# A change to a kernel

A Trainium2 kernel in raw Bass. Each change is traced through the code before it is run; then its result is given, and at the end why.

## The inputs

The reference program's inputs, by name, type and shape:

~~~text
L0_attn_x: float32 [8, 256, 128]
L0_attn_Wq: float32 [512, 128]
L0_attn_Wk: float32 [512, 128]
L0_attn_Wv: float32 [1024, 128]
L0_attn_Wg: float32 [1024, 128]
L0_attn_Wo: float32 [128, 1024]
L0_attn_gn_weight: float32 [1024]
L0_attn_gn_bias: float32 [1024]
L0_ffn_ln1_g: float32 [128]
L0_ffn_ln1_b: float32 [128]
L0_ffn_w_qkv: float32 [128, 384]
L0_ffn_b_qkv: float32 [384]
L0_ffn_w_o: float32 [128, 128]
L0_ffn_b_o: float32 [128]
L0_ffn_ln2_g: float32 [128]
L0_ffn_ln2_b: float32 [128]
L0_ffn_gate_w: float32 [128, 8]
L0_ffn_gate_b: float32 [8]
L0_ffn_W1: float32 [8, 128, 512]
L0_ffn_b1: float32 [8, 512]
L0_ffn_W2: float32 [8, 512, 128]
L0_ffn_b2: float32 [8, 128]
~~~

## The kernel

This version passes the check below. Parts that the changes do not touch are left out, as marked.

~~~python
from contextlib import ExitStack
import numpy as np
import concourse.bass as bass
from concourse import mybir
F32 = mybir.dt.float32
F32R = mybir.dt.float32r
U32 = mybir.dt.uint32
ALU = mybir.AluOpType
ACT = mybir.ActivationFunctionType
AX = mybir.AxisListType
P = 128
SEQ = 256
D = 128
CT = 4
CH = CT * P
CB = CH // SEQ
EPS = 1e-5
HA, DK = 16, 8
GA = 4
E, FT = 8, 4
HR, DR = 8, 64
AUG = 24
class Signal:
    def __init__(self, sem, per):
        self.sem, self.per = sem, per
    def __call__(self, n, k):
        return n * self.per + k
def constants(NT):
    inv = (1.0 / np.float32(10000.0) ** (np.arange(0, DR, 2, dtype=np.float32) / np.float32(DR))).astype(np.float32)
# ... lines 30 to 36 stand in the diff
    for h in range(HR):
        rel = np.arange(P)[None, :] - s
        diag = np.where(rel >= 0, gamma[h] ** np.maximum(rel, 0), 0.0)
        dec[:, h, 0:P] = diag
        dec[:, h, P:2 * P] = gamma[h] ** (rel + P)
        dec[:, h, 2 * P:] = diag
    dec *= DR ** -0.5
    mask = np.zeros((P, 2), np.float32)
    for j in range(4):
        mask[32 * j + 16:32 * j + 24, 0] = -1.0
        mask[32 * j + 8:32 * j + 16, 1] = -1.0
    return {
        "c_ident": np.eye(P, dtype=np.float32), "c_cos": cos, "c_sin": sin,
# ... lines 50 to 55 stand in the diff
    NT = NTOK // P
    NCH = NTOK // CH
    ctx = ExitStack()
    scope = [ctx]
    with ctx:
        def sb(name, shape, dt=F32):
            return scope[0].enter_context(nc.sbuf_tensor(name, shape, dt))
# ... lines 63 to 84 stand in the diff
        sin = sb("sin", [P, SEQ])
# ... lines 86 to 93 stand in the diff
        mhalf = sb("mhalf", [P, CT])
        B1, GNW, GNB, G1, L1B, G2, L2B = 0, 32, 40, 48, 49, 50, 51
# ... lines 96 to 106 left out
        hT = sb("hT", [P, CH])
# ... lines 108 to 117 left out
        x1 = sb("x1", [P, CT, D])
        st2 = sb("st2", [P, CT, 6])
# ... lines 120 to 126 stand in the diff
        tif = sb("tif", [P, CT, 2])
        dv = sb("dv", [P, CT])
        ev = sb("ev", [P, CT])
# ... lines 130 to 132 left out
        ew_a = sb("ew_a", [P, CT, E])
# ... lines 134 to 140 stand in the diff
        scope[0] = ctx
        zT = sb("zT", [P, SEQ])
# ... lines 143 to 147 left out
        vr = sb("vr", [P, 2, 2, HR * P])
        sgT = sb("sgT", [P, 2, HR, SEQ])
# ... lines 150 to 153 left out
        oh = sb("oh", [P, 2, 2, P])
# ... lines 155 to 172 stand in the diff
        r.update({k: sg("r_" + k, v) for k, v in dict(
            zTp=1, zT=1, qkp=8, rab=16, rot=8, vp=4, vr=4, gp=4, th=4, sgT=4, scp=8, sc=8, op=8, ost=16, omv=16,
            chain=8, ors=8, shift=8, oh=16, ohTp=8, on=8, yT=8, wop=1, x_done=1).items()})
        stored = ctx.enter_context(nc.semaphore("stored"))
# ... lines 177 to 184 stand in the diff
            eng.pre(e, n0, 0)
            eng.turn(e, n0 - 1, -1, False, True, False)
            eng.steps(e, n0, 0, False, True)
            eng.turn(e, n0, 0, True, True, False)
            with e.Fori(1, NCH - 1) as c:
                eng.steps(e, c + n0, c, True, True)
                eng.turn(e, c + n0, c, True, True, True)
# ... lines 192 to 198 stand in the diff
        def filler(first, on, do):
            piece = first
            def fill(many):
                nonlocal piece
                for _ in range(many if on else 0):
# ... lines 204 to 219 stand in the diff
            eng.steps(e, NCH - 1, range(2 * HR + LAG), True, False)
            for p in OUT:
                eng.piece(e, 2 * NCH - 1, NCH - 1, 1, p)
# ... lines 223 to 231 left out
        def wait_earlier(e, sig, n, k):
            count = sig(n, k)
            if not (isinstance(count, int) and count <= 0):
# ... lines 235 to 265 stand in the diff
            with e.Fori(0, NCH) as c:
                e.wait_ge(f["x_done"].sem, f["x_done"](c + NCH, 1))
                e.dma_start(out_tok[:, bass.ds(c * CT, CT), :], x_sb[:, bass.ds(c * CT, CT), :]).then_inc(stored, 16)
            e.wait_ge(stored, 16 * NCH)
        class PoolFfn:
# ... lines 271 to 298 left out
                    e.wait_ge(f["stat2"].sem, f["stat2"](n, 8))
# ... lines 300 to 303 left out
                    e.tensor_tensor(r2[:], ln_t[:, 5, :], mhalf[:], ALU.pow).then_inc(f["rstd2"].sem, 1)
                fill(PIECES - REST - 3)
            @staticmethod
            def piece(e, n, c, piece):
                if not finishes(piece):
                    return
                x = piece // 4 - 1
                e.wait_ge(f["tmp"].sem, f["tmp"](n, x + 1))
                before = f["acc"] if x else f["acc0"]
                e.wait_ge(before.sem, before(n, x or 1))
                e.sem_inc(passed)
                xc = x_flat[:, bass.ds(c * CH, CH)]
                e.tensor_tensor(xc, xc, tmp[:, x % 2, :], ALU.add).then_inc((f["acc"] if x < E - 1 else f["x_done"]).sem, 1)
            @staticmethod
# ... lines 318 to 323 stand in the diff
                if ahead:
# ... lines 325 to 327 left out
            def experts(e, n, c):
                for piece in range(PIECES):
                    PoolFfn.piece(e, n, c, piece)
        class PoolRet:
            @staticmethod
            def norm(e, c):
                e.wait_ge(r["stat"].sem, r["stat"](c, 8))
                e.sem_inc(passed)
                e.tensor_scalar(ln_t[:, 0, :], mv[:, :, 1], 1.0, EPS, ALU.mult, ALU.add).then_inc(r["chain_z"].sem, 1)
                e.wait_ge(r["chain_z"].sem, r["chain_z"](c, 1))
# ... lines 338 to 344 stand in the diff
                    e.tensor_tensor((kr if i % 2 else qr)[:, bb, i // 2, :], ra[:, i % 2, :], rb[:, i % 2, :], ALU.add).then_inc(r["rot"].sem, 1)
            @staticmethod
            def steps(e, c, steps, before, after):
# ... lines 348 to 356 left out
                def gate(u):
                    h, bb = u % HR, u // HR % 2
                    e.wait_ge(r["on"].sem, r["on"](2 * c, u + 1))
                    if h == 0:
                        e.wait_ge(r["sgT"].sem, r["sgT"](2 * c, 4 * (u // HR) + 4))
# ... lines 362 to 372 left out
        def _(e):
            e.memset(mhalf[:], -0.5).then_inc(zeroed.sem, 1)
            e.memset(vaug[:], 0.0).then_inc(zeroed.sem, 1)
# ... lines 376 to 385 stand in the diff
            for t in range(CT):
# ... lines 387 to 389 left out
        class DveFfn:
# ... lines 391 to 394 left out
            def rows(e, n, c):
                e.wait_ge(f["stat"].sem, f["stat"](n, 8))
                e.wait_ge(f["rstd"].sem, f["rstd"](n, 1))
                for t in range(CT):
                    e.tensor_scalar(z[:, t, :], x_flat[:, bass.ds((c * CT + t) * D, D)], mv[:, t, 0:1], r12[:, t:t + 1],
# ... lines 400 to 405 stand in the diff
            def weigh(e, n, s):
                bb, g = divmod(s, GA)
# ... lines 408 to 420 left out
            def piece(e, n, piece):
                if not finishes(piece):
                    return
                x = piece // 4 - 1
                e.wait_ge(f["outp"].sem, f["outp"](n, x + 1))
                if x == 0:
                    e.wait_ge(f["ew"].sem, f["ew"](n, 1))
                if x:
                    e.wait_ge(f["acc"].sem, f["acc"](n, max(x - 1, 1)))
                e.tensor_tensor(tmp[:, x % 2, :].rearrange("p (t d) -> p t d", d=D), ps[:, 7, :].rearrange("p (t d) -> p t d", d=D),
                                ew[:, :, x:x + 1].broadcast_to([P, CT, D]), ALU.mult).then_inc(f["tmp"].sem, 1)
# ... lines 432 to 437 stand in the diff
                    bb, g = divmod(s, GA)
                    e.wait_ge(f["mTp"].sem, f["mTp"](n, s + 1))
                    e.tensor_tensor(qm[:, s % 2, :], ps[:, 5, 0:SEQ], qp[:, g, bb * SEQ:(bb + 1) * SEQ].bitcast(F32), ALU.add).then_inc(f["qm"].sem, 1)
# ... lines 441 to 448 left out
                    fill(FILL - 1)
# ... lines 450 to 455 stand in the diff
                def pack(*groups):
                    for i in groups if head else ():
                        e.wait_ge(f["hi"].sem, f["hi"](n + 1, i + 1))
# ... lines 459 to 464 stand in the diff
                    DveFfn.weigh(e, n, 7)
# ... lines 466 to 471 left out
                    e.wait_ge(f["x1p"].sem, f["x1p"](n, 1))
                    e.wait_ge(f["xnb"].sem, f["xnb"](n, 1))
                    e.tensor_tensor(x1c, ps[:, 4, :], xn[:].rearrange("p t d -> p (t d)"), ALU.add).then_inc(f["x1"].sem, 1)
                    e.wait_ge(f["x1"].sem, f["x1"](n, 1))
# ... lines 476 to 479 left out
                    e.wait_ge(f["stat2"].sem, f["stat2"](n, 8))
                    e.wait_ge(f["rstd2"].sem, f["rstd2"](n, 1))
                    for t in range(CT):
                        e.tensor_scalar(o_tm[:, t, :], x1[:, t, :], mv2[:, t, 0:1], r2[:, t:t + 1], ALU.subtract, ALU.mult).then_inc(f["z2"].sem, 1)
# ... lines 484 to 490 left out
                fill(2)
# ... lines 492 to 497 stand in the diff
                    e.wait_ge(f["b2p"].sem, f["b2p"](n, 1))
                    e.wait_ge(f["half"].sem, f["half"](n, 1))
                    e.tensor_tensor(xc, xc, ps[:, 4, :], ALU.add).then_inc(f["acc0"].sem, 1)
# ... lines 501 to 505 left out
                        e.wait_ge(f["tmp"].sem, f["tmp"](n - 1, E))
# ... lines 507 to 509 left out
            def residual(e, n, c):
                for t in range(CT):
# ... lines 512 to 517 stand in the diff
                e.sem_inc(passed)
                for t in range(CT):
                    e.max(top[:, t, :], lg[:, t, :]).then_inc(f["top"].sem, 1)
                e.wait_ge(f["top"].sem, f["top"](n, 4))
                e.tensor_tensor(dv[:], top[:, :, 1], top[:, :, 0], ALU.subtract).then_inc(f["dv"].sem, 1)
                for t in range(CT):
                    e.max_index(tix[:, t, :], top[:, t, :], lg[:, t, :]).then_inc(f["tix"].sem, 1)
                e.wait_ge(f["tix"].sem, f["tix"](n, 4))
                e.tensor_copy(tif[:], tix[:, :, 0:2]).then_inc(f["dv"].sem, 1)
            @staticmethod
            def route(e, n):
                e.wait_ge(f["ev"].sem, f["ev"](n, 1))
                e.tensor_scalar(den[:], ev[:], 2.0, 2.0, ALU.mult, ALU.add).then_inc(f["gw"].sem, 1)
                e.wait_ge(f["gw"].sem, f["gw"](n, 1))
                e.reciprocal(gw1[:], den[:]).then_inc(f["gw"].sem, 1)
                e.wait_ge(f["gw"].sem, f["gw"](n, 2))
                e.tensor_tensor(gw2[:], ev[:], gw1[:], ALU.mult).then_inc(f["gw"].sem, 1)
                e.wait_ge(f["gw"].sem, f["gw"](n, 3))
                e.wait_ge(f["dv"].sem, f["dv"](n, 2))
                for t in range(CT):
                    e.tensor_scalar(ew_a[:, t, :], iota[:], tif[:, t, 0:1], gw1[:, t:t + 1], ALU.is_equal, ALU.mult).then_inc(f["ewab"].sem, 1)
                    e.tensor_scalar(ew_b[:, t, :], iota[:], tif[:, t, 1:2], gw2[:, t:t + 1], ALU.is_equal, ALU.mult).then_inc(f["ewab"].sem, 1)
                e.wait_ge(f["ewab"].sem, f["ewab"](n, 8))
                e.tensor_tensor(ewn[:], ew_a[:], ew_b[:], ALU.add).then_inc(f["ewn"].sem, 1)
            @staticmethod
            def experts(e, n, c):
                for piece in range(PIECES):
                    DveFfn.piece(e, n, piece)
# ... lines 546 to 551 stand in the diff
                e.wait_ge(r["stat"].sem, r["stat"](c, 8))
                e.wait_ge(r["rstd"].sem, r["rstd"](c, 1))
                for t in range(CT):
                    e.tensor_scalar(z[:, t, :], x_flat[:, bass.ds((c * CT + t) * D, D)], mv[:, t, 0:1], r1[:, t:t + 1],
                                    ALU.subtract, ALU.mult).then_inc(r["z"].sem, 1)
            @staticmethod
            def norm(e, c):
# ... lines 559 to 566 stand in the diff
                        e.wait_ge(r["qkp"].sem, r["qkp"](s, i + 1))
                        wait_earlier(e, r["rot"], s, i - 1)
                        e.tensor_tensor(dst[:, i % 2, :], bank[:, k * SEQ:(k + 1) * SEQ], table[:], ALU.mult).then_inc(r["rab"].sem, 1)
                if 13 <= p <= 16:
                    i = p - 13
                    e.wait_ge(r["th"].sem, r["th"](s, i + 1))
                    e.scalar_tensor_tensor(sgT[:, bb, 2 * i:2 * i + 2, :], th[:, i % 2, :].rearrange("p (h t) -> p h t", h=2), 1.0,
                                           bank.rearrange("p (h t) -> p h t", h=2), ALU.add, ALU.mult).then_inc(r["sgT"].sem, 1)
# ... lines 575 to 581 stand in the diff
                    e.wait_ge(r["scp"].sem, r["scp"](2 * c, u + 1))
                    wait_earlier(e, r["op"], 2 * c, u - 1)
                    e.tensor_tensor(sc[:, u % 2, :], ps[:, u % 2, 0:3 * P], decay[:, u % HR, :], ALU.mult).then_inc(r["sc"].sem, 1)
# ... lines 585 to 598 left out
                for u in steps:
# ... lines 600 to 609 left out
                    if u == 5 and after:
# ... lines 611 to 641 stand in the diff
                pass
            @staticmethod
            def evac_out(e, n, s):
                e.wait_ge(f["pv"].sem, f["pv"](n, 2 * s + 2))
                if s >= 2:
# ... lines 647 to 660 stand in the diff
                def grown(u):
# ... lines 662 to 666 left out
                for s in range(8):
                    fill(1)
                    grown(2 * s)
                    if s:
                        ActFfn.evac_out(e, n, s - 1)
# ... lines 672 to 677 stand in the diff
                fill = filler(REST, moe, lambda piece: ActFfn.hidden(e, n - 1, piece))
                def query_key(*groups):
                    for i in groups if head else ():
                        e.wait_ge(f["qkp"].sem, f["qkp"](n + 1, i + 1))
                        if i >= 2:
# ... lines 683 to 688 stand in the diff
                fill(1)
                if tail:
                    e.wait_ge(f["oTp"].sem, f["oTp"](n, 1))
                    e.activation(oT[:], ps[:, 5, :], ACT.Identity).then_inc(f["oT"].sem, 1)
# ... lines 693 to 697 left out
                    e.wait_ge(f["h2Tp"].sem, f["h2Tp"](n, 1))
                    e.activation(h2n[:], ps[:, 5, :], ACT.Identity, scale=vec[:, G2:G2 + 1], bias=vec[:, L2B:L2B + 1]).then_inc(f["h2n"].sem, 1)
                query_key(4)
                fill(1)
                if tail:
                    e.wait_ge(f["dv"].sem, f["dv"](n, 1))
                    e.activation(ev[:], dv[:], ACT.Exp).then_inc(f["ev"].sem, 1)
# ... lines 705 to 711 stand in the diff
                    e.activation(ewT[:], ps[0:E, 5, :], ACT.Identity).then_inc(f["ewT"].sem, 1)
# ... lines 713 to 729 stand in the diff
                    e.activation(vr[:, bb, i // 2, (i % 2) * 512:(i % 2 + 1) * 512], bank, ACT.Identity).then_inc(r["vr"].sem, 1)
                if 13 <= p <= 16:
                    i = p - 13
                    e.wait_ge(r["gp"].sem, r["gp"](s, i + 1))
                    wait_earlier(e, r["sgT"], s, i - 1)
                    e.activation(th[:, i % 2, :], bank, ACT.Tanh, scale=0.5).then_inc(r["th"].sem, 1)
            @staticmethod
            def steps(e, c, steps, before, after):
                def normed(u):
# ... lines 739 to 741 left out
                    for q in range(2):
                        e.activation(oh[:, b, q, :], ps[:, 2 + b, q * P:(q + 1) * P], ACT.Identity, scale=ors[:, b, 1, q:q + 1],
                                     bias=ors[:, b, 2, q:q + 1]).then_inc(r["oh"].sem, 1)
                def affine(u):
# ... lines 746 to 748 left out
                    e.activation(on[:, u % 2, :], ps[:, 4, 0:SEQ], ACT.Identity, scale=vec[:, GNW + h:GNW + h + 1],
                                 bias=vec[:, GNB + h:GNB + h + 1]).then_inc(r["on"].sem, 1)
                for u in steps:
# ... lines 752 to 755 left out
                        affine(u - 3)
# ... lines 757 to 775 stand in the diff
            last.then_inc(sig.sem, 1)
        class PeFfn:
# ... lines 778 to 781 left out
            def scores(e, n, s, pr):
                bb, g = divmod(s, GA)
# ... lines 784 to 811 left out
            def values(e, n, s, pr):
                bb, g = divmod(s, GA)
# ... lines 814 to 826 left out
            def out_t(e, n, s):
# ... lines 828 to 830 left out
                for q in range(2):
# ... lines 832 to 845 stand in the diff
                        if x >= 2:
                            e.wait_ge(f["tmp"].sem, f["tmp"](n, x - 1))
                        else:
                            e.wait_ge(f["ew"].sem, f["ew"](n, 1))
                    for i in range(FT):
                        last = e.matmul(ps[:, 7, k * D:(k + 1) * D], hid[:, (x - 1) % 2, i, k * P:(k + 1) * P], w2[:, x - 1, i, :],
                                        start=(i == 0), stop=(i == FT - 1))
                    if k == 3:
                        last.then_inc(f["outp"].sem, 1)
# ... lines 855 to 885 left out
            def turn(e, n, c, tail, head, moe):
                fill = filler(REST, moe, lambda piece: PeFfn.expert_piece(e, n - 1, piece))
                def query_key(*groups):
                    for i in groups if head else ():
                        if i == 2:
                            e.wait_ge(f["vaug"].sem, f["vaug"](n + 1, 1))
                        if i >= 4:
# ... lines 893 to 898 stand in the diff
                fill(1)
                if tail:
                    PeFfn.out_t(e, n, 7)
# ... lines 902 to 914 stand in the diff
                    last.then_inc(f["x1p"].sem, 1)
# ... lines 916 to 920 left out
                    e.wait_ge(f["z2"].sem, f["z2"](n, 4))
# ... lines 922 to 924 left out
                    e.wait_ge(f["h2n"].sem, f["h2n"](n, 1))
                    for t in range(CT):
                        last = e.matmul(ps[:, 4, t * E:(t + 1) * E], h2n[:, t * P:(t + 1) * P], gate_w[:], start=True, stop=True)
                    last.then_inc(f["lgp"].sem, 1)
# ... lines 929 to 938 left out
                    last.then_inc(f["ewTp"].sem, 1)
# ... lines 940 to 946 stand in the diff
                fill(PIECES - REST - 9)
# ... lines 948 to 970 stand in the diff
                    wait_earlier(e, r["x_done"], s, 0)
                    for h in range(HR):
                        last = e.matmul(ps[:, 5, t * D:(t + 1) * D], yT[:, bb, h, t * P:(t + 1) * P], rwo[:, h, :], start=(h == 0), stop=(h == HR - 1))
# ... lines 974 to 988 stand in the diff
                        e.wait_ge(r["zT"].sem, r["zT"](s, 1))
                    i = p - 1
                    for k, w in enumerate((rw, rrot)):
                        last = e.matmul(bank[:, k * SEQ:(k + 1) * SEQ], w[:, i // 2 + 4 * (i % 2), :], zT[:], start=True, stop=True)
                    last.then_inc(r["qkp"].sem, 1)
                elif p <= 12:
                    t, half = divmod(p - 9, 2)
                    w = rw[:, 8 + 4 * half:12 + 4 * half, :].rearrange("p k o -> p (k o)")
                    e.matmul(bank, zT[:, t * P:(t + 1) * P], w, start=True, stop=True).then_inc(r["vp"].sem, 1)
                else:
                    for k in range(2):
                        last = e.matmul(bank[:, k * SEQ:(k + 1) * SEQ], rw[:, 16 + 2 * (p - 13) + k, :], zT[:], start=True, stop=True)
                    last.then_inc(r["gp"].sem, 1)
            @staticmethod
            def steps(e, c, steps, before, after):
                def scores(u):
                    h, bb = u % HR, u // HR % 2
# ... lines 1006 to 1016 left out
                        e.wait_ge(r["vr"].sem, r["vr"](2 * c, 4 * (u // HR) + 4))
# ... lines 1018 to 1028 left out
                for u in steps:
# ... lines 1030 to 1034 left out
                    if on_way(u - 3, before):
                        normed_t(u - 3)
# ... lines 1037 to 1070 stand in the diff
    out = nc.dram_tensor("out_x", x.shape, F32, kind="ExternalOutput").ap()
    build(nc, aps, out)
    return run(nc, [arrays], core_ids=[0]).results[0]["out_x"]
~~~

## The check

Each version is built for the chip and then run in the instruction-level simulator with its race detector on. The run must end, and the outputs must be finite and agree with the reference within bounds. A version can fail by a data race, a semaphore race, a deadlock, NaN or inf, wrong values, a read of memory that it has not written, or a refusal by the build. The simulator fills memory that was never written with NaN and refuses most reads of bytes that still belong to an earlier tile.

## Change 1, to the kernel above

~~~diff
--- before.py
+++ after.py
@@ -30,7 +30,7 @@
     fr = np.arange(SEQ, dtype=np.float32)[:, None] * inv[None, :]
     emb = np.concatenate([fr, fr], -1)
     cos = np.tile(np.cos(emb).T, (2, 1)).astype(np.float32)
-    sin = np.tile(np.sin(emb).T, (2, 1)).astype(np.float32)
+    sin = np.tile(np.sin(emb).T * np.where(np.arange(DR) < DR // 2, -1.0, 1.0)[:, None], (2, 1)).astype(np.float32)
     gamma = 1.0 - np.exp2(-5.0 - np.arange(HR, dtype=np.float64))
     s = np.arange(P)[:, None]
     dec = np.zeros((P, HR, 3 * P))
@@ -50,6 +50,26 @@
         "c_decay": dec.astype(np.float32).reshape(P, HR * 3 * P),
         "c_iota": np.tile(np.arange(E, dtype=np.float32), (P, 1)), "c_mask": mask,
     }
+def laid_out(w):
+    def strips(v):
+        v = v.reshape(-1, GA, 4, 1, DK)
+        return np.concatenate([v, v, v, np.zeros_like(v)], 3).reshape(-1, GA * P)
+    def tiles(v):
+        return v.reshape(-1, P, v.shape[1]).transpose(2, 0, 1)
+    qkv, bias = w["L0_ffn_w_qkv"], w["L0_ffn_b_qkv"]
+    bqk = np.stack([strips(bias[k * D:(k + 1) * D]).reshape(GA, P).T for k in range(2)], 1)
+    bqk[AUG::32, 1, :] = 1.0
+    qk = np.concatenate([w["L0_attn_Wq"], w["L0_attn_Wk"]], 0)
+    swapped = qk.reshape(-1, 2, DR // 2, D)[:, ::-1].reshape(qk.shape)
+    gn = [w["L0_attn_gn_" + k].reshape(HR, P).T for k in ("weight", "bias")]
+    ln = [w["L0_ffn_" + k][:, None] for k in ("ln1_g", "ln1_b", "ln2_g", "ln2_b")]
+    return {
+        "wqp": strips(qkv[:, 0:D]), "wkp": strips(qkv[:, D:2 * D]), "wv": qkv[:, 2 * D:], "bqk": bqk,
+        "vec": np.concatenate([w["L0_ffn_b1"].reshape(E * FT, P).T] + gn + ln, 1),
+        "w1": w["L0_ffn_W1"].transpose(1, 0, 2), "w2": w["L0_ffn_W2"].reshape(E, FT, P, D).transpose(2, 0, 1, 3),
+        "rw": tiles(np.concatenate([qk, w["L0_attn_Wv"], w["L0_attn_Wg"]], 0)), "rrot": tiles(swapped),
+        "rwo": w["L0_attn_Wo"].reshape(D, HR, P).transpose(2, 1, 0),
+    }
 def build(nc, a, out):
     x_d = a["L0_attn_x"]
     NTOK = x_d.shape[0] * x_d.shape[1]
@@ -63,22 +83,19 @@
         def sg(name, per):
             return Signal(ctx.enter_context(nc.semaphore(name)), per)
         x_sb = sb("x_sb", [P, NT, D])
-        w1 = sb("w1", [P, E, FT * P])
+        w1h = sb("w1h", [P, E, FT * P], F32R)
+        w1l = sb("w1l", [P, E, FT * P], F32R)
         w2 = sb("w2", [P, E, FT, D])
-        wqkv = sb("wqkv", [P, 3 * D])
+        wv = sb("wv", [P, D])
         wqp = sb("wqp", [P, GA, 4, 4, DK])
         wkp = sb("wkp", [P, GA, 4, 4, DK])
         wo = sb("wo", [P, D])
         gate_w = sb("gate_w", [P, E])
         b2 = sb("b2", [E, D])
-        bqkv = sb("bqkv", [1, 3 * D])
-        bqp = sb("bqp", [1, 2, GA, 4, 4, DK])
-        one1 = sb("one1", [1, 1])
         bqk = sb("bqk", [P, 2, GA])
         bv_bc = sb("bv_bc", [P, D])
         bo_bc = sb("bo_bc", [P, D])
         gb_bc = sb("gb_bc", [P, E])
-        vec_rows = sb("vec_rows", [52, P])
         vec = sb("vec", [P, 52])
         ident = sb("ident", [P, P])
         cos = sb("cos", [P, SEQ])
@@ -86,8 +103,6 @@
         decay = sb("decay", [P, HR, 3 * P])
         iota = sb("iota", [P, E])
         mask = sb("mask", [P, 2])
-        ret_in = sb("ret_in", [P, 24, P])
-        wo_in = sb("wo_in", [P, HR * P])
         rw = sb("rw", [P, 24, P])
         rrot = sb("rrot", [P, 8, P])
         rwo = sb("rwo", [P, HR, D])
@@ -120,7 +135,7 @@
         mv2 = sb("mv2", [P, CT, 2])
         r2 = sb("r2", [P, CT])
         h2n = sb("h2n", [P, CH])
-        h2T = sb("h2T", [P, CH])
+        ewT = sb("ewT", [E, CH])
         lg = sb("lg", [P, CT, E])
         top = sb("top", [P, CT, 8])
         tix = sb("tix", [P, CT, 8], U32)
@@ -134,7 +149,8 @@
         ew_b = sb("ew_b", [P, CT, E])
         ewn = sb("ewn", [P, CT, E])
         ew = sb("ew", [P, CT, E])
-        ewT = sb("ewT", [E, CH])
+        h2h = sb("h2h", [P, CH], F32R)
+        h2l = sb("h2l", [P, CH], F32R)
         hid = sb("hid", [P, 2, FT, CH])
         tmp = sb("tmp", [P, 2, CH])
         ffn_only.close()
@@ -155,18 +171,14 @@
         on = sb("on", [P, 2, SEQ])
         yT = sb("yT", [P, 2, HR, SEQ])
         ps = ctx.enter_context(nc.psum_tensor("ps", [P, 8, 512], F32))
-        ld = {k: ctx.enter_context(nc.semaphore("ld_" + k)) for k in ("x", "w", "r", "moe")}
+        ld = {k: ctx.enter_context(nc.semaphore("ld_" + k)) for k in ("x0", "x", "w", "late", "moe", "r")}
         zeroed = sg("zeroed", 0)
-        spread = sg("spread", 0)
-        vec_ps = sg("vec_ps", 0)
-        vec_sb = sg("vec_sb", 0)
-        rw_ps = sg("rw_ps", 0)
-        rw_sb = sg("rw_sb", 0)
-        rot_w = sg("rot_w", 0)
+        w1_high = sg("w1_high", 0)
+        w1_low = sg("w1_low", 0)
         f = {k: sg("f_" + k, v) for k, v in dict(
             stat=8, rstd=1, xn=4, z=4, xnb=1, hTp=1, hT=1, qkp=8, tqk=8, hi=8, pack=8, vps=1, vaug=1,
             s_ps=16, smax=16, mTp=8, qm=8, st_ps=16, pexp=16, pv=16, ou=8, oqp=8, rec=8, o_tm=8, oTp=1, oT=1,
-            x1p=1, x1=1, stat2=8, rstd2=1, z2=4, h2Tp=1, h2n=1, h2T=1, lgp=1, lg=1, top=4, tix=4, dv=2, ev=1, gw=3, ewab=8,
+            x1p=1, x1=1, stat2=8, rstd2=1, z2=4, h2Tp=1, h2n=1, h2h=1, h2l=1, lgp=1, lg=1, top=4, tix=4, dv=2, ev=1, gw=3, ewab=8,
             ewn=1, ew=1, ewTp=1, ewT=1, half=1, b2p=1, acc0=1, zps=32, hid=32, outp=8, tmp=8, acc=7, x_done=1, chain=6, chain2=1).items()}
         r = {k: sg("r_" + k, v) for k, v in dict(
             stat=8, rstd=1, z=4, chain_z=1).items()}
@@ -177,8 +189,9 @@
         passed = ctx.enter_context(nc.semaphore("passed"))
         x_flat = x_sb[:].rearrange("p n d -> p (n d)")
         x_tok = x_d.rearrange("b (t p) d -> p (b t) d", p=P)
+        w1_in = hid[:].rearrange("p b k t -> p (b k t)")
         out_tok = out.rearrange("b (t p) d -> p (b t) d", p=P)
-        NLD_W, NLD_MOE, NLD_R = 17, 3, 8
+        NLD_W, NLD_LATE, NLD_MOE, NLD_R = 8, 6, 2, 6
         block = ctx.enter_context(nc.Block())
         def run_ffn(e, eng, rnd):
             n0 = rnd * NCH
@@ -192,7 +205,13 @@
             last = n0 + NCH - 1
             eng.steps(e, last, NCH - 1, True, False)
             eng.turn(e, last, NCH - 1, True, False, True)
-            eng.experts(e, last, NCH - 1)
+        def run(e, ffn, ret):
+            run_ffn(e, ffn, 0)
+            start_ret(e, ret)
+            ffn.experts(e, NCH - 1, NCH - 1)
+            run_ret(e, ret)
+            run_ffn(e, ffn, 1)
+            ffn.experts(e, 2 * NCH - 1, NCH - 1)
         PIECES = 4 * (E + 1)
         START, FILL = 2, 3
         REST = START + 8 * FILL
@@ -204,16 +223,19 @@
                     do(piece)
                     piece += 1
             return fill
+        def hidden_bank(piece, alone):
+            return 0 if alone and piece % 2 else 6
         def finishes(piece):
             return piece >= 4 and piece % 4 == 3
         PROJ, OUT = 17, (17, 18)
         PLAN = (((0,), (1,)), ((2,), (3,)), ((4,), (5,)), ((6,), (7,)),
                 ((8,), (OUT[0],)), ((9, 10), (OUT[1],)), ((11, 12), (13,)), ((14, 15), (16,)))
         LAG = 4
-        def run_ret(e, eng):
+        def start_ret(e, eng):
             eng.norm(e, 0)
             for p in range(PROJ):
-                eng.piece(e, 0, 0, 0, p)
+                eng.piece(e, 0, 0, 0, p, 2)
+        def run_ret(e, eng):
             eng.steps(e, 0, range(2 * HR), False, True)
             with e.Fori(1, NCH - 1) as c:
                 eng.steps(e, c, range(2 * HR), True, True)
@@ -235,31 +257,25 @@
                 e.wait_ge(sig.sem, count)
         @block.sync
         def _(e):
-            e.dma_start(x_sb[:], x_tok).then_inc(ld["x"], 16)
+            e.dma_start(x_sb[:, 0:CT, :], x_tok[:, 0:CT, :]).then_inc(ld["x0"], 16)
             for dst, src in (
-                (ident[:], a["c_ident"]), (wqkv[:], a["L0_ffn_w_qkv"]),
-                (bqkv[:], a["L0_ffn_b_qkv"].unsqueeze(0)),
-                (vec_rows[B1:B1 + 32, :], a["L0_ffn_b1"].rearrange("e (k f) -> (e k) f", f=P)),
-                (vec_rows[GNW:GNW + 8, :], a["L0_attn_gn_weight"].rearrange("(h f) -> h f", f=P)),
-                (vec_rows[GNB:GNB + 8, :], a["L0_attn_gn_bias"].rearrange("(h f) -> h f", f=P)),
-                (vec_rows[G1:G1 + 1, :], a["L0_ffn_ln1_g"].unsqueeze(0)),
-                (vec_rows[L1B:L1B + 1, :], a["L0_ffn_ln1_b"].unsqueeze(0)),
-                (vec_rows[G2:G2 + 1, :], a["L0_ffn_ln2_g"].unsqueeze(0)),
-                (vec_rows[L2B:L2B + 1, :], a["L0_ffn_ln2_b"].unsqueeze(0)),
-                (mask[:], a["c_mask"]), (iota[:], a["c_iota"]),
-                (bv_bc[:], a["L0_ffn_b_qkv"][2 * D:3 * D].partition_broadcast(P)),
-                (bo_bc[:], a["L0_ffn_b_o"].partition_broadcast(P)),
-                (gb_bc[:], a["L0_ffn_gate_b"].partition_broadcast(P)),
-                (wo[:], a["L0_ffn_w_o"]), (gate_w[:], a["L0_ffn_gate_w"]),
+                (ident[:], a["c_ident"]), (vec[:], a["vec"]), (wv[:], a["wv"]), (bqk[:], a["bqk"]),
+                (wqp[:].rearrange("p g j a k -> p (g j a k)"), a["wqp"]), (wkp[:].rearrange("p g j a k -> p (g j a k)"), a["wkp"]),
+                (bv_bc[:], a["L0_ffn_b_qkv"][2 * D:3 * D].partition_broadcast(P)), (mask[:], a["c_mask"]),
             ):
                 e.dma_start(dst, src).then_inc(ld["w"], 16)
-            e.dma_start(w1[:], a["L0_ffn_W1"].rearrange("e d f -> d e f")).then_inc(ld["moe"], 16)
-            e.dma_start(w2[:], a["L0_ffn_W2"].rearrange("e (k f) d -> f e k d", f=P)).then_inc(ld["moe"], 16)
-            e.dma_start(b2[:], a["L0_ffn_b2"]).then_inc(ld["moe"], 16)
-            for name, at in (("Wq", 0), ("Wk", 4), ("Wv", 8), ("Wg", 16)):
-                w = a["L0_attn_" + name].rearrange("(k o) i -> o k i", o=P)
-                e.dma_start(ret_in[:, at:at + w.shape[1], :], w).then_inc(ld["r"], 16)
-            e.dma_start(wo_in[:], a["L0_attn_Wo"]).then_inc(ld["r"], 16)
+            e.dma_start(x_sb[:, CT:, :], x_tok[:, CT:, :]).then_inc(ld["x"], 16)
+            for dst, src in (
+                (iota[:], a["c_iota"]), (wo[:], a["L0_ffn_w_o"]), (gate_w[:], a["L0_ffn_gate_w"]),
+                (bo_bc[:], a["L0_ffn_b_o"].partition_broadcast(P)), (gb_bc[:], a["L0_ffn_gate_b"].partition_broadcast(P)),
+                (b2[:], a["L0_ffn_b2"]),
+            ):
+                e.dma_start(dst, src).then_inc(ld["late"], 16)
+            e.dma_start(w1_in, a["w1"].rearrange("p x f -> p (x f)")).then_inc(ld["moe"], 16)
+            e.dma_start(w2[:], a["w2"]).then_inc(ld["moe"], 16)
+            e.dma_start(rw[:], a["rw"]).then_inc(ld["r"], 16)
+            e.dma_start(rrot[:], a["rrot"]).then_inc(ld["r"], 16)
+            e.dma_start(rwo[:], a["rwo"]).then_inc(ld["r"], 16)
             e.dma_start(decay[:], a["c_decay"].rearrange("p (h k) -> p h k", h=HR)).then_inc(ld["r"], 16)
             e.dma_start(cos[:], a["c_cos"]).then_inc(ld["r"], 16)
             e.dma_start(sin[:], a["c_sin"]).then_inc(ld["r"], 16)
@@ -318,6 +334,8 @@
             def steps(e, n, c, moe, ahead):
                 fill = filler(0, moe, lambda piece: PoolFfn.piece(e, n - 1, c - 1, piece))
                 fill(START + FILL)
+                if not moe:
+                    e.wait_ge(ld["late"], 16 * NLD_LATE)
                 e.wait_ge(f["xn"].sem, f["xn"](n, 4))
                 e.tensor_tensor(xn[:], xn[:], bo_bc[:].unsqueeze(1).broadcast_to([P, CT, D]), ALU.add).then_inc(f["xnb"].sem, 1)
                 fill(4 * FILL)
@@ -338,7 +356,7 @@
                 e.sem_inc(passed)
                 e.tensor_tensor(r1[:], ln_t[:, 0, :], mhalf[:], ALU.pow).then_inc(r["rstd"].sem, 1)
             @staticmethod
-            def piece(e, s, c, bb, p):
+            def piece(e, s, c, bb, p, base=6):
                 if 1 <= p <= 8:
                     i = p - 1
                     e.wait_ge(r["rab"].sem, r["rab"](s, 2 * i + 2))
@@ -376,10 +394,7 @@
             e.memset(msp[:], 0.0).then_inc(zeroed.sem, 1)
             e.wait_ge(zeroed.sem, 3)
             e.memset(vaug[:, :, :, DK:DK + 1], 1.0).then_inc(zeroed.sem, 1)
-            e.wait_ge(ld["w"], 16 * NLD_W)
-            run_ffn(e, PoolFfn, 0)
-            run_ret(e, PoolRet)
-            run_ffn(e, PoolFfn, 1)
+            run(e, PoolFfn, PoolRet)
         def norm_stats(e, n, src, s_, m_, sig):
             for t in range(CT):
                 e.bn_stats(s_[:, t, :], src(t)).then_inc(sig.sem, 1)
@@ -400,6 +415,8 @@
                                     ALU.subtract, ALU.mult).then_inc(f["z"].sem, 1)
             @staticmethod
             def pre(e, n, c):
+                if n:
+                    e.wait_ge(r["x_done"].sem, 2 * NCH)
                 DveFfn.stats(e, n, c)
                 DveFfn.rows(e, n, c)
             @staticmethod
@@ -432,6 +449,8 @@
             @staticmethod
             def steps(e, n, c, moe, ahead):
                 fill = filler(0, moe, lambda piece: DveFfn.piece(e, n - 1, piece))
+                if not moe:
+                    e.wait_ge(ld["x"], 16)
                 DveFfn.biggest(e, n, 0)
                 fill(START)
                 for s in range(8):
@@ -450,6 +469,9 @@
                     if s:
                         DveFfn.weigh(e, n, s - 1)
                     fill(1)
+                    if not moe and n == 0:
+                        e.wait_ge(w1_high.sem, s + 1)
+                        e.tensor_tensor(w1l[:, s, :], w1_in[:, s * FT * P:(s + 1) * FT * P], w1h[:, s, :].bitcast(F32), ALU.subtract).then_inc(w1_low.sem, 1)
             @staticmethod
             def turn(e, n, c, tail, head, moe):
                 fill = filler(REST, moe, lambda piece: DveFfn.piece(e, n - 1, piece))
@@ -459,6 +481,9 @@
                         e.wait_ge(f["tqk"].sem, f["tqk"](n + 1, i + 1))
                         e.scalar_tensor_tensor((kp if i % 2 else qp)[:, i // 2, :], hi[:, i % 2, :], mask[:, i % 2:i % 2 + 1], tqk[:, i % 2, :],
                                                ALU.mult, ALU.add).then_inc(f["pack"].sem, 1)
+                if not tail:
+                    e.wait_ge(ld["w"], 16 * NLD_W)
+                    e.wait_ge(zeroed.sem, 4)
                 xc = x_flat[:, bass.ds(c * CH, CH)] if tail else None
                 x1c = x1[:].rearrange("p t d -> p (t d)")
                 if tail:
@@ -492,6 +517,8 @@
                 pack(5)
                 if tail:
                     DveFfn.route(e, n)
+                    e.wait_ge(f["h2h"].sem, f["h2h"](n, 1))
+                    e.tensor_tensor(h2l[:], h2n[:], h2h[:].bitcast(F32), ALU.subtract).then_inc(f["h2l"].sem, 1)
                 pack(6, 7)
                 fill(3)
                 if tail:
@@ -512,6 +539,7 @@
                     e.tensor_scalar(xn[:, t, :], x_flat[:, bass.ds((c * CT + t) * D, D)], mv[:, t, 0:1], r1[:, t:t + 1], ALU.subtract, ALU.mult).then_inc(f["xn"].sem, 1)
             @staticmethod
             def choose(e, n):
+                e.wait_ge(ld["late"], 16 * NLD_LATE)
                 e.wait_ge(f["lgp"].sem, f["lgp"](n, 1))
                 e.tensor_tensor(lg[:], ps[:, 4, 0:CT * E].rearrange("p (t x) -> p t x", x=E), gb_bc[:].unsqueeze(1).broadcast_to([P, CT, E]), ALU.add).then_inc(f["lg"].sem, 1)
                 e.wait_ge(f["lg"].sem, f["lg"](n, 1))
@@ -546,6 +574,8 @@
         class DveRet:
             @staticmethod
             def stats(e, c):
+                first = isinstance(c, int) and c == 0
+                e.wait_ge(f["x_done"].sem, 1 if first else NCH)
                 norm_stats(e, c, lambda t: x_flat[:, bass.ds((c * CT + t) * D, D)], st, mv, r["stat"])
             @staticmethod
             def rows(e, c):
@@ -559,8 +589,10 @@
                 DveRet.stats(e, c)
                 DveRet.rows(e, c)
             @staticmethod
-            def piece(e, s, c, bb, p):
-                bank = ps[:, 6 + p % 2, :]
+            def piece(e, s, c, bb, p, base=6):
+                bank = ps[:, base + p % 2, :]
+                if p == 0:
+                    e.wait_ge(ld["r"], 16 * NLD_R)
                 if 1 <= p <= 8:
                     i = p - 1
                     for k, (table, dst) in enumerate(((cos, ra), (sin, rb))):
@@ -575,7 +607,7 @@
                 if p == OUT[1]:
                     e.wait_ge(r["wop"].sem, r["wop"](s, 1))
                     xs = x_flat[:, bass.ds(s * (SEQ // P * D), SEQ // P * D)]
-                    e.tensor_tensor(xs, ps[:, 5, 0:SEQ // P * D], xs, ALU.add).then_inc(r["x_done"].sem, 1)
+                    e.scalar_tensor_tensor(xs, ps[:, 5, 0:SEQ // P * D], 0.5, xs, ALU.mult, ALU.add).then_inc(r["x_done"].sem, 1)
             @staticmethod
             def steps(e, c, steps, before, after):
                 def decayed(u):
@@ -611,31 +643,8 @@
                         DveRet.rows(e, c + 1)
         @block.vector
         def _(e):
-            e.memset(wqp[:], 0.0).then_inc(spread.sem, 1)
-            e.memset(wkp[:], 0.0).then_inc(spread.sem, 1)
-            e.memset(bqp[:], 0.0).then_inc(spread.sem, 1)
-            e.memset(one1[:], 1.0).then_inc(spread.sem, 1)
-            e.wait_ge(spread.sem, 4)
-            e.wait_ge(ld["w"], 16 * NLD_W)
-            for k, wp in enumerate((wqp, wkp)):
-                for part in range(3):
-                    e.tensor_copy(wp[:, :, :, part, :], wqkv[:, k * D:(k + 1) * D].rearrange("p (g j k) -> p g j k", g=GA, k=DK)).then_inc(spread.sem, 1)
-                    e.tensor_copy(bqp[:, k, :, :, part, :], bqkv[:, k * D:(k + 1) * D].rearrange("p (g j k) -> p g j k", g=GA, k=DK)).then_inc(spread.sem, 1)
-            e.memset(bqp[:, 1, :, :, 3, 0:1], 1.0).then_inc(spread.sem, 1)
-            e.wait_ge(ld["x"], 16)
-            e.wait_ge(zeroed.sem, 4)
-            e.wait_ge(vec_sb.sem, 2)
-            run_ffn(e, DveFfn, 0)
-            e.wait_ge(f["x_done"].sem, NCH)
-            e.wait_ge(ld["r"], 16 * NLD_R)
-            e.wait_ge(rw_sb.sem, 8)
-            src = rw[:, 0:8, :].rearrange("p k (h a d) -> p (k h) a d", a=2, d=32)
-            dst = rrot[:].rearrange("p k (h a d) -> p (k h) a d", a=2, d=32)
-            e.tensor_scalar(dst[:, :, 0, :], src[:, :, 1, :], -1.0, None, ALU.mult).then_inc(rot_w.sem, 1)
-            e.tensor_copy(dst[:, :, 1, :], src[:, :, 0, :]).then_inc(rot_w.sem, 1)
-            run_ret(e, DveRet)
-            e.wait_ge(r["x_done"].sem, 2 * NCH)
-            run_ffn(e, DveFfn, 1)
+            e.wait_ge(ld["x0"], 16)
+            run(e, DveFfn, DveRet)
         class ActFfn:
             @staticmethod
             def pre(e, n, c):
@@ -647,14 +656,14 @@
                     e.wait_ge(f["oqp"].sem, f["oqp"](n, s - 1))
                 e.activation(ou[:, s % 2, :], ps[:, 4, 0:SEQ], ACT.Identity).then_inc(f["ou"].sem, 1)
             @staticmethod
-            def hidden(e, n, piece):
+            def hidden(e, n, piece, alone=False):
                 x, k = divmod(piece, 4)
                 if x == E:
                     return
                 e.wait_ge(f["zps"].sem, f["zps"](n, piece + 1))
                 if k == 0 and x >= 2:
                     e.wait_ge(f["outp"].sem, f["outp"](n, x - 1))
-                e.activation(hid[:, x % 2, k, :], ps[:, 6, :], ACT.Relu, bias=vec[:, B1 + piece:B1 + piece + 1]).then_inc(f["hid"].sem, 1)
+                e.activation(hid[:, x % 2, k, :], ps[:, hidden_bank(piece, alone), :], ACT.Relu, bias=vec[:, B1 + piece:B1 + piece + 1]).then_inc(f["hid"].sem, 1)
             @staticmethod
             def steps(e, n, c, moe, ahead):
                 fill = filler(0, moe, lambda piece: ActFfn.hidden(e, n - 1, piece))
@@ -672,6 +681,9 @@
                     fill(1)
                     grown(2 * s + 1)
                     fill(FILL - 2)
+                    if not moe and n == 0:
+                        e.wait_ge(ld["moe"], 16 * NLD_MOE)
+                        e.activation(w1h[:, s, :], w1_in[:, s * FT * P:(s + 1) * FT * P], ACT.Identity).then_inc(w1_high.sem, 1)
                 ActFfn.evac_out(e, n, 7)
             @staticmethod
             def turn(e, n, c, tail, head, moe):
@@ -683,6 +695,8 @@
                             e.wait_ge(f["pack"].sem, f["pack"](n + 1, i - 1))
                         e.activation(hi[:, i % 2, :], ps[:, i % 4, :], ACT.Identity, bias=bqk[:, i % 2, i // 2:i // 2 + 1]).then_inc(f["hi"].sem, 1)
                         e.activation(tqk[:, i % 2, :], ps[:, i % 4, :], ACT.Identity, bias=bqk[:, i % 2, i // 2:i // 2 + 1]).then_inc(f["tqk"].sem, 1)
+                if not tail:
+                    e.wait_ge(ld["w"], 16 * NLD_W)
                 if head:
                     e.wait_ge(f["hTp"].sem, f["hTp"](n + 1, 1))
                     e.activation(hT[:], ps[:, 3, :], ACT.Identity, scale=vec[:, G1:G1 + 1], bias=vec[:, L1B:L1B + 1]).then_inc(f["hT"].sem, 1)
@@ -705,7 +719,7 @@
                 fill(1)
                 if tail:
                     e.wait_ge(f["h2n"].sem, f["h2n"](n, 1))
-                    e.activation(h2T[:], h2n[:], ACT.Identity).then_inc(f["h2T"].sem, 1)
+                    e.activation(h2h[:], h2n[:], ACT.Identity).then_inc(f["h2h"].sem, 1)
                 query_key(5, 6, 7)
                 if tail:
                     e.wait_ge(f["ewTp"].sem, f["ewTp"](n, 1))
@@ -713,17 +727,17 @@
             @staticmethod
             def experts(e, n, c):
                 for piece in range(PIECES):
-                    ActFfn.hidden(e, n, piece)
+                    ActFfn.hidden(e, n, piece, True)
         class ActRet:
             @staticmethod
             def norm(e, c):
                 pass
             @staticmethod
-            def piece(e, s, c, bb, p):
-                bank = ps[:, 6 + p % 2, :]
+            def piece(e, s, c, bb, p, base=6):
+                bank = ps[:, base + p % 2, :]
                 if p == 0:
                     e.wait_ge(r["zTp"].sem, r["zTp"](s, 1))
-                    e.activation(zT[:], bank[:, 0:SEQ], ACT.Identity).then_inc(r["zT"].sem, 1)
+                    e.activation(zT[:], ps[:, 5, 0:SEQ], ACT.Identity).then_inc(r["zT"].sem, 1)
                 if 9 <= p <= 12:
                     i = p - 9
                     e.wait_ge(r["vp"].sem, r["vp"](s, i + 1))
@@ -757,19 +771,7 @@
                     planned(e, ActRet, c, u, 1, before, after)
         @block.scalar
         def _(e):
-            e.wait_ge(vec_ps.sem, 2)
-            e.activation(vec[:], ps[:, 0, 0:52], ACT.Identity).then_inc(vec_sb.sem, 1)
-            e.activation(bqk[:], ps[:, 1, 0:8].rearrange("p (k g) -> p k g", k=2), ACT.Identity).then_inc(vec_sb.sem, 1)
-            e.wait_ge(vec_sb.sem, 2)
-            run_ffn(e, ActFfn, 0)
-            for i in range(8):
-                e.wait_ge(rw_ps.sem, i + 1)
-                if i < 6:
-                    e.activation(rw[:, 4 * i:4 * i + 4, :], ps[:, i, :].rearrange("p (k o) -> p k o", k=4), ACT.Identity).then_inc(rw_sb.sem, 1)
-                else:
-                    e.activation(rwo[:, 4 * (i - 6):4 * (i - 6) + 4, :], ps[:, i, :].rearrange("p (k o) -> p k o", k=4), ACT.Identity, scale=0.5).then_inc(rw_sb.sem, 1)
-            run_ret(e, ActRet)
-            run_ffn(e, ActFfn, 1)
+            run(e, ActFfn, ActRet)
         def transposes(e, dst, src, sig):
             for t in range(CT):
                 last = e.transpose(dst(t), src(t), ident[:])
@@ -832,14 +834,19 @@
                     last = e.transpose(ps[:, 5, q * P:(q + 1) * P], ou[:, s % 2, q * P:(q + 1) * P], ident[:])
                 last.then_inc(f["oqp"].sem, 1)
             @staticmethod
-            def expert_piece(e, n, piece):
+            def expert_piece(e, n, piece, alone=False):
                 x, k = divmod(piece, 4)
                 if x < E:
                     if piece == 0:
-                        e.wait_ge(f["h2T"].sem, f["h2T"](n, 1))
-                    else:
-                        e.wait_ge(f["hid"].sem, f["hid"](n, piece))
-                    e.matmul(ps[:, 6, :], w1[:, x, k * P:(k + 1) * P], h2T[:], start=True, stop=True).then_inc(f["zps"].sem, 1)
+                        e.wait_ge(f["h2l"].sem, f["h2l"](n, 1))
+                        e.wait_ge(w1_low.sem, E)
+                    held = 2 if alone else 1
+                    if piece >= held:
+                        e.wait_ge(f["hid"].sem, f["hid"](n, piece + 1 - held))
+                    parts = ((w1h, h2h), (w1l, h2h), (w1h, h2l))
+                    for i, (w, h) in enumerate(parts):
+                        last = e.matmul(ps[:, hidden_bank(piece, alone), :], w[:, x, k * P:(k + 1) * P], h[:], start=(i == 0), stop=(i == 2))
+                    last.then_inc(f["zps"].sem, 1)
                 if x:
                     if k == 0:
                         e.wait_ge(f["hid"].sem, f["hid"](n, FT * x))
@@ -893,6 +900,8 @@
                             e.wait_ge(f["tqk"].sem, f["tqk"](n + 1, i - 3))
                         wp = (wkp if i % 2 else wqp)[:, i // 2, :, :, :].rearrange("p j a k -> p (j a k)")
                         e.matmul(ps[:, i % 4, :], wp, hT[:], start=True, stop=True).then_inc(f["qkp"].sem, 1)
+                if not tail:
+                    e.wait_ge(ld["w"], 16 * NLD_W)
                 if head:
                     e.wait_ge(f["z"].sem, f["z"](n + 1, 4))
                     transposes(e, lambda t: ps[:, 3, t * P:(t + 1) * P], lambda t: z[:, t, :], f["hTp"])
@@ -902,13 +911,14 @@
                 if head:
                     e.wait_ge(f["hT"].sem, f["hT"](n + 1, 1))
                     for t in range(CT):
-                        last = e.matmul(ps[:, 2, t * D:(t + 1) * D], hT[:, t * P:(t + 1) * P], wqkv[:, 2 * D:], start=True, stop=True)
+                        last = e.matmul(ps[:, 2, t * D:(t + 1) * D], hT[:, t * P:(t + 1) * P], wv[:], start=True, stop=True)
                     last.then_inc(f["vps"].sem, 1)
                 if tail:
                     e.wait_ge(f["o_tm"].sem, f["o_tm"](n, 8))
                     transposes(e, lambda t: ps[:, 5, t * P:(t + 1) * P], lambda t: o_tm[:, t, :], f["oTp"])
                 query_key(0)
                 if tail:
+                    e.wait_ge(ld["late"], 16 * NLD_LATE)
                     e.wait_ge(f["oT"].sem, f["oT"](n, 1))
                     for t in range(CT):
                         last = e.matmul(ps[:, 4, t * D:(t + 1) * D], oT[:, t * P:(t + 1) * P], wo[:], start=True, stop=True)
@@ -940,7 +950,6 @@
                 fill(1)
                 if tail:
                     e.wait_ge(f["ewT"].sem, f["ewT"](n, 1))
-                    e.wait_ge(ld["moe"], 16 * NLD_MOE)
                     for t in range(CT):
                         last = e.matmul(ps[:, 4, t * D:(t + 1) * D], ewT[:, t * P:(t + 1) * P], b2[:], start=True, stop=True)
                     last.then_inc(f["b2p"].sem, 1)
@@ -948,23 +957,21 @@
             @staticmethod
             def experts(e, n, c):
                 for piece in range(PIECES):
-                    PeFfn.expert_piece(e, n, piece)
+                    PeFfn.expert_piece(e, n, piece, True)
         class PeRet:
             @staticmethod
             def norm(e, c):
                 pass
             @staticmethod
             def released(e, s, p):
-                if p == 0:
-                    e.wait_ge(r["zT"].sem, r["zT"](s, 1))
-                elif p <= 8:
+                if p <= 8:
                     e.wait_ge(r["rab"].sem, r["rab"](s, 2 * p))
                 elif p <= 12:
-                    wait_earlier(e, r["vr"], s, p - 8)
+                    e.wait_ge(r["vr"].sem, r["vr"](s, p - 8))
                 else:
-                    wait_earlier(e, r["sgT"], s, p - 12)
-            @staticmethod
-            def piece(e, s, c, bb, p):
+                    e.wait_ge(r["sgT"].sem, r["sgT"](s, p - 12))
+            @staticmethod
+            def piece(e, s, c, bb, p, base=6):
                 if p in OUT:
                     t = p - OUT[0]
                     e.wait_ge(r["yT"].sem, r["yT"](s, 8))
@@ -974,15 +981,17 @@
                     if t == 1:
                         last.then_inc(r["wop"].sem, 1)
                     return
-                bank = ps[:, 6 + p % 2, :]
-                if p >= 2:
+                bank = ps[:, base + p % 2, :]
+                if p >= 3:
                     PeRet.released(e, s, p - 2)
-                elif not (isinstance(s, int) and s == 0):
-                    PeRet.released(e, s - 1, PROJ - 1 - p)
+                elif p and not (isinstance(s, int) and s == 0):
+                    PeRet.released(e, s - 1, p + PROJ - 3)
                 if p == 0:
+                    e.wait_ge(ld["r"], 16 * NLD_R)
                     e.wait_ge(r["z"].sem, r["z"](c, 4))
+                    wait_earlier(e, r["x_done"], s, -2)
                     for t in range(2):
-                        last = e.transpose(bank[:, t * P:(t + 1) * P], z[:, 2 * bb + t, :], ident[:])
+                        last = e.transpose(ps[:, 5, t * P:(t + 1) * P], z[:, 2 * bb + t, :], ident[:])
                     last.then_inc(r["zTp"].sem, 1)
                 elif p <= 8:
                     if p == 1:
@@ -1037,34 +1046,14 @@
                     planned(e, PeRet, c, u, 1, before, after)
         @block.tensor
         def _(e):
-            e.wait_ge(ld["w"], 16 * NLD_W)
-            e.transpose(ps[:, 0, 0:52], vec_rows[:], ident[0:52, 0:52]).then_inc(vec_ps.sem, 1)
-            e.wait_ge(spread.sem, 17)
-            for k in range(2):
-                for g in range(GA):
-                    last = e.matmul(ps[:, 1, 4 * k + g:4 * k + g + 1], bqp[:, k, g, :, :, :].rearrange("p j a k -> p (j a k)"), one1[:], start=True, stop=True)
-            last.then_inc(vec_ps.sem, 1)
-            e.wait_ge(vec_sb.sem, 2)
-            e.wait_ge(zeroed.sem, 4)
-            run_ffn(e, PeFfn, 0)
-            e.wait_ge(ld["r"], 16 * NLD_R)
-            e.wait_ge(f["x_done"].sem, NCH)
-            for i in range(8):
-                for k in range(4):
-                    src = ret_in[:, 4 * i + k, :] if i < 6 else wo_in[:, (4 * (i - 6) + k) * P:(4 * (i - 6) + k + 1) * P]
-                    last = e.transpose(ps[:, i, k * P:(k + 1) * P], src, ident[:])
-                last.then_inc(rw_ps.sem, 1)
-            e.wait_ge(rw_sb.sem, 8)
-            e.wait_ge(rot_w.sem, 2)
-            run_ret(e, PeRet)
-            run_ffn(e, PeFfn, 1)
+            run(e, PeFfn, PeRet)
 def kernel(**inputs):
     import concourse.bacc as bacc
     from concourse.bass_utils import run_bass_kernel_spmd as run
     x = np.asarray(inputs["L0_attn_x"])
     nc = bacc.Bacc("TRN2", target_bir_lowering=False, num_devices=1)
     arrays, aps = {}, {}
-    for name, v in {**inputs, **constants(x.shape[0] * x.shape[1] // P)}.items():
+    for name, v in {**inputs, **laid_out({k: np.asarray(v) for k, v in inputs.items()}), **constants(x.shape[0] * x.shape[1] // P)}.items():
         v = np.ascontiguousarray(v)
         arrays["in_" + name] = v
         aps[name] = nc.dram_tensor("in_" + name, v.shape, mybir.dt.from_np(v.dtype), kind="ExternalInput").ap()
~~~

### Trace

1. Hunks in order.
- Host side: `sin` takes the rotation sign; `laid_out` builds `wqp`, `wkp`, `wv`, `bqk`, `vec`, `w1`, `w2`, `rw`, `rrot`, `rwo`.
- SBUF: `w1` becomes F32R `w1h`/`w1l`; staging buffers go; `ewT` takes the place of `h2T`; `h2h`, `h2l` sit before `hid`.
- Semaphores: `ld` splits into x0, x, w, late, moe, r; `w1_high`, `w1_low`, `h2h`, `h2l` are new.
- `run` puts `start_ret` (banks 2 and 3) ahead of the last chunk's `experts` (hidden banks 6 and 0).
- `w1_in` aliases `hid`; DMAs are regrouped; waits move into `turn`, `steps`, `pre`, `choose` and `piece`.
- Retention: `zTp` moves to bank 5, `released` is reindexed, 0.5 moves to the output add. The preambles of the vector, scalar and tensor blocks go.

2. Host layouts. `strips` gives [v, v, v, 0] per (g, j), the same order as the removed copies; `bqk[AUG::32, 1, :] = 1.0` hits part 3, element 0. `vec` has 32+8+8+4 = 52 columns in the order B1, GNW, GNB, G1, L1B, G2, L2B. `tiles` yields [i, k, o], as the removed transposes did. `swapped` exchanges 32-row halves, and `sin` is negative on rows 0-31 of each 64, so the product equals the old negated half. `rwo` loses 0.5 and `scalar_tensor_tensor(..., 0.5, xs, ALU.mult, ALU.add)` restores it. Values agree.

3. DMA counts. w: 8 = `NLD_W`. late: iota, wo, gate_w, bo, gb, b2 = 6. moe: 2. r: rw, rrot, rwo, decay, cos, sin = 6. Every wait is for the full count, which the Trainium skill (DMA: Bandwidth & Descriptors) requires before data may be taken as landed.

4. Removed load waits. PE, DVE and Act each wait for `ld["w"]` in the first `turn`. Pool waits for late before `bo_bc`; DVE does so in `choose` before `gb_bc` and `iota`; PE does so before `wo`, which also covers `gate_w` and `b2`. For `w2`, PE waits `w1_low` to 8; DVE produced that after `w1_high`, and Act produced that after `ld["moe"]` 32. DVE waits `zeroed` 4, so vaug's setup precedes DVE's later work. The x remainder is awaited in `steps` before any look-ahead rows.

5. Weight split. `hid` holds 2*4*512 = 4096 floats, and `w1` has 8*512 = 4096. Act rounds slice s into `w1h`; DVE waits `s + 1`, then writes `w1l`. Can `hid` be overwritten first? Act's first hidden write waits `zps`, and PE piece 0 waits `w1_low` 8, after both readers. Can it lock? Act's slice s follows `grown(2*s + 1)`, which needs the visible `qm` of trip s; DVE issues that before its wait on slice s. No cycle shows.

6. Three-part matmul. start on i=0 and stop on i=2 in one bank; operands are F32R, written as F32R by Act and DVE. `h2l` waits `h2h`; PE waits `h2l`. DVE does `pack(5)` and `route` before that wait, and Act's `h2h` needs only `h2n`, so Act's later `query_key(7)`, which needs six packs, is fed. No deadlock.

7. Alone banks. Piece 0 uses bank 6, piece 1 bank 0, and piece 2 waits `hid` 1, the reader of bank 6. Piece 31 uses bank 0; piece 32 waits `hid` 32. Both hidden banks have been read before `run_ret`. Bank 7 is different: for x=1..8 PE waits only `f["tmp"](n, x - 1)` when x >= 2. At piece 35, PE has waited for 7 tmp reads and increments `outp` to 8. It does not wait for the eighth.

8. `start_ret`. p=0 uses bank 5, p=1 bank 3, p=2 bank 2, p=3 waits `rab` 2, and so on to p=16. DVE's stats wait `x_done` 1 for chunk 0, which finishes inside the run. Whether the buffers written here (zT, ra, rb, qr, kr, vr, sgT, th) lie clear of `ew`, `h2h`, `h2l`, `hid`, `tmp`, which stay live for `experts`, depends on lines 96 to 153, partly left out. Placing `h2h` and `h2l` beside `hid` fits such an arrangement; no finding.

9. Bank 5 in steady state. For batch s, p=0 waits `r["x_done"]` s-2. It runs at u=0 of batch s-1, when the last OUT was for batch s-3, so the count is s-2. The next OUT follows `zT`, which PE waits at p=1. Closed.

10. First trip of `run_ret`. Who orders DVE's eighth read of bank 7 against PE's next write of it? PLAN[0] is `((0,), (1,))`: at u=0 PE issues p=0 and then p=1 for s=1, with base 6. `bank = ps[:, base + p % 2, :]` gives bank 7 for p=1. The waits that p=0 and p=1 make before that write are:
- `ld["r"]`, long met;
- `r["z"](0, 4)`, met in `start_ret`;
- `wait_earlier(e, r["x_done"], 1, -2)`, count -1, skipped;
- `released(0, 15)`, that is `r["sgT"](0, 3)`, met in `start_ret` before `experts`;
- `r["zT"](1, 1)`, from Act, whose path through `experts` waits `zps` and `outp` up to 7 only.

None comes from DVE after its eighth `tmp`. The old block had `e.wait_ge(f["x_done"].sem, NCH)` on PE, and it is removed.

11. Could something else close it? `scores(0)` uses rotated q and k, finished in `start_ret`. A `values(0)` before the second PLAN slot would wait `sc(0)`, which DVE produces after its experts. Lines 1030 to 1034 are left out, so whether values run at u or at u-1 is not shown. Printed lags (`affine(u - 3)`, `normed_t(u - 3)`) suit one step between scores and values, and then u=0 holds no wait on DVE work after its eighth `tmp`. DVE's eighth `tmp` also waits `acc` 6 from Pool, so it can lag PE. The Trainium skill (PSUM) says engines on one bank and quadrant at once raise a collision; nothing in hardware arbitrates.

12. Bank 6 at p=2 is safe through hid 32. Banks 2 and 3 under the first `op` follow `sc` from DVE, which comes after its `sgT` work. Round 1's `pre` waits `r["x_done"]` 2*NCH on DVE. SBUF shrinks: the staging buffers removed outweigh the extra 16 KiB of `w1l` and the 2 KiB net of `h2h`/`h2l`.

13. Weighing. Values, load counts and the weight split hold. The one unclosed access is PE's p=1 write into bank 7 at the start of `run_ret` against DVE's last `tmp` read, left without its old `x_done` wait; only an unprinted `values(0)` order could close it. The SBUF overlay of step 8 is a second place of the same kind. The forecast is a data race on PSUM bank 7, held with moderate confidence.

Verdict before the run: it fails with a data race (chance of passing: 42 in 100).

### Result

The version failed with a data race.

~~~text
PsumBankConflict: PSUM bank conflict (core 0): PE WRITE(ps) and the earlier DVE READ(ps) both use PSUM bank 7, partitions 0-31, and nothing orders them: the earlier instruction is DVE instruction #492 and engine PE is only synchronized with DVE instructions through #491.
Prior Instruction I-2299 : DVE TensorTensor wait:S[f_acc]>=27 out=[dt.float32@tmp_set+512:[[1024, 128], [1, 512]]] in=[dt.float32@ps_set+3584:[[4096, 128], [1, 512]], dt.float32@ew_set+7:[[32, 128], [8, 4], [0, 128]]] op=AluOpType.mult  update:S[f_tmp]++1
Current Instruction I-8589 :  PE Matmult wait:S[r_zT]>=2 out=[dt.float32@ps_set+3584:[[4096, 128], [1, 256]]] in=[dt.float32@zT_set:[[256, 128], [1, 256]], dt.float32@rw_set:[[3072, 128], [1, 128]]] start_tensor_calc=True stop_tensor_calc=True tile_size=(128, 128) tile_position=(0, 0) 
~~~

## Trying a fix

Step 10 found this fault. DVE #492 is the eighth `tmp` product: `f_acc>=27` is 7*3+6, and `ew_set+7` is x=7. PE's write at `ps_set+3584` (7*512, bank 7) is p=1 for s=1, where `r_zT>=2` carries no order after that read. PE needs its removed `x_done` wait back.

~~~diff
--- before.py
+++ after.py
@@ -959,4 +959,5 @@
                 for piece in range(PIECES):
                     PeFfn.expert_piece(e, n, piece, True)
+                e.wait_ge(f["x_done"].sem, f["x_done"](n, 1))
         class PeRet:
             @staticmethod
~~~

Pool increments `x_done` only after waiting for all eight `tmp`, so PE's new wait orders DVE's read before `run_ret`. It also puts Pool's last read of `tmp` before PE's later signals, which helps where retention buffers share that space. Pool's last piece needs nothing that PE issues afterwards, so no deadlock follows. The counts are `NCH` and `2 * NCH`. The risk left is a later fault in `run_ret` or round 1 that this one hid. Chance of passing: 82 in 100.

The patched version passed the check.

The run confirms that the added order removes the conflict; the patched version was not run on a chip. It cures the fault but adds more order than this pair needs, since PE could wait for `f["tmp"](n, 8)` before its bank 7 write: PE holds all of `run_ret`, not only its bank 7 write, until Pool's last add. That gives up some of the overlap, while `start_ret` stays ahead of `experts`. After the second round PE has no later work, so that wait protects nothing. The buffer sharing in the forecast guesses at left-out lines.

## Why change 1 failed

The rule comes from the Trainium skill's PSUM page: two engines on one bank and quadrant at the same time collide unarbitrated, with error 1004 and mostly wrong read data. A run on a chip could therefore read wrong data where the two overlap, or PE's new values where its write lands first. Before change 1, PE's wait for `f["x_done"]` at `NCH` stood ahead of the retention, and Pool raises the last of these only after `f["tmp"](n, 8)`.

The trace in hindsight. Step 10 decided it, on the gap opened in step 7. Step 10 has one false count: Act waits "`outp` up to 7 only"; `hidden` returns at `x == E`, so its largest wait is `f["outp"](n, 6)`, at x=7. The finding is unaffected.

Step 5's `grown`, step 8's overlay, the place of the pieces in steps 9 and 10 (`planned`), step 11's place of `values(0)` and step 12's `op` order rest on left-out lines. The message's `r_zT>=2` bears out the place of p=1 in step 10. The result settles step 11: nothing there ordered the pair. The overlay of step 8 raised no finding when the patched version passed the simulator.

To carry over. When a phase-boundary wait is removed so that two phases overlap, check for each PSUM bank and quadrant the next phase touches that its first access is ordered after the last access by any other engine, since an in-loop wait may cover only the last but one.
